# A change to a kernel

A Trainium2 kernel in raw Bass. Each change is traced through the code before it is run; then its result is given, and at the end why.

## The inputs

From the reference program:

~~~python
kernel_name = 'mk_recurrent_d1_jaxref_r8_2ecb94'
~~~

The reference program's inputs, by name, type and shape:

~~~text
L0_attn_hidden_states: float32 [8, 512, 256]
L0_attn_q_a_w: float32 [192, 256]
L0_attn_q_a_ln_w: float32 [192]
L0_attn_q_b_w: float32 [3072, 192]
L0_attn_kv_a_w: float32 [128, 256]
L0_attn_kv_a_ln_w: float32 [64]
L0_attn_kv_b_w: float32 [4096, 64]
L0_attn_o_w: float32 [256, 2048]
L0_ffn_w1: float32 [8, 256, 1024]
L0_ffn_b1: float32 [8, 1024]
L0_ffn_w2: float32 [8, 1024, 256]
L0_ffn_b2: float32 [8, 256]
~~~

## The kernel

This version passes the check below. Parts that the changes do not touch are left out, as marked.

~~~python
from contextlib import ExitStack
import numpy as np
import concourse.bass as bass
from concourse import mybir
FP32 = mybir.dt.float32
FP32R = mybir.dt.float32r
FP16 = mybir.dt.float16
ALU = mybir.AluOpType
ACT = mybir.ActivationFunctionType
P = 128
BATCH, SEQ, DIM = 8, 512, 256
TOKENS = BATCH * SEQ
HEADS, NOPE, ROPE, VDIM = 16, 128, 64, 128
QK = NOPE + ROPE
Q_LORA, KV_LORA = 192, 64
EXPERTS, FF = 8, 1024
CAP = SEQ // EXPERTS
LN_EPS, RMS_EPS = 1e-5, 1e-6
SCALE = QK ** -0.5
ROPE_THETA = 10000.0
TILES = SEQ // P
KD = DIM // P
GROUPS = 4
GH = HEADS // GROUPS
HW = KV_LORA + ROPE
GW = GH * HW
LATENT = Q_LORA + KV_LORA + ROPE
PAIRS = HEADS // 2
UNITS = HEADS * TILES
FT = FF // P
LAG_E, MIX = 1, 13
LAG_H, LAG_L = (4, 5), (6, 7)
MIXED_TURN, PROJECT = 20, 24
LATENT_STEPS, FLIP_STEPS = (5, 13, 21, 29), (19, 27, 35, 39)
LAG_Q = 3
ROPE_STEP, NOPE_STEP, ROTATE_STEP, ADD_STEP = -22, -10, -12, -8
QUERY_H, QUERY_L = -3, -1
TANH_STEP, GATE_STEPS, OUT_STEPS = 44, (46, 50), (17, 18)
BY_TENSOR, BLOCKS = 2, ((0, 3), (3, 6), (6, 10))
BLOCK_STEPS = ((4, 5, 6), (4, 4, 4))
LAST_MIX, LAST_TURN = (2, 3), 5
STORE_HEADS, GATE_HEADS, TOKENS_HEADS, RESIDUAL_HEADS = (5, 6), (7, 8), (10, 11, 12, 13), (14, 15)
P_SCALE = 2.0 ** 12
C_SCALE = 2.0 ** 8
OUT_SCALE = 0.5 / (P_SCALE * C_SCALE)
LW = KV_LORA + 1
NEG = -3.0e38
def fp(ap):
    return ap.bitcast(FP32)
def build(nc, x, q_a_w, q_a_ln, q_b_w, kv_a_w, kv_a_ln, kv_b_w, o_w, w1, b1, w2, b2, cos_t, sin_t, out):
    z_dram = nc.dram_tensor("z_scratch", [TOKENS, DIM], FP32, kind="Internal").ap()
    xt_dram = nc.dram_tensor("xt_scratch", [P, 2, KD, TOKENS], FP32, kind="Internal").ap()
    ctx = ExitStack()
    with ctx:
        def sb(name, shape, dt=FP32, where=ctx):
            return where.enter_context(nc.sbuf_tensor(name, shape, dt))
        bank = [ctx.enter_context(nc.psum_tensor(f"bank{i}", [P, 512], FP32)) for i in range(8)]
        keep = dict(
            ident=sb("ident", [P, P]),
            xs=sb("xs", [P, 2, KD, SEQ], FP32R),
            s_zst=ctx.enter_context(nc.semaphore("z_stored")),
            s_xs=ctx.enter_context(nc.semaphore("tokens_loaded")),
            minus_half=sb("minus_half", [P, TILES]),
            wa_h=sb("wa_h", [P, KD, LATENT], FP32R),
            wa_l=sb("wa_l", [P, KD, LATENT], FP32R),
            wq_h=sb("wq_h", [P, 2, HEADS * HW], FP32R),
            wq_l=sb("wq_l", [P, 2, HEADS * HW], FP32R),
            wo_h=sb("wo_h", [P, PAIRS, DIM], FP32R),
            wo_l=sb("wo_l", [P, PAIRS, DIM], FP32R),
            warm=sb("warm", [P, 1]),
            b1t=sb("b1t", [P, EXPERTS * FT]),
            mask=sb("mask", [P, SEQ]),
            mean_sq=sb("mean_sq", [P, 2, 2]),
            rms=sb("rms", [P, 2, 2]),
        )
        for name in ("rope", "mask_made", "rms_eps_added", "rms_ready", "query_latents_scaled", "keys_normed", "key_products",
                     "latents_scaled", "latents_hi_made", "query_products", "queries_turned", "queries_hi_made",
                     "queries_split", "first_turned", "latents_split", "rope_rows_swapped_even", "rope_rows_swapped_odd"):
            keep["s_" + name] = ctx.enter_context(nc.semaphore(name))
        keep["s_swapped"] = keep["s_rope_rows_swapped_even"], keep["s_rope_rows_swapped_odd"]
        with ExitStack() as early:
            keep.update(
                x_in=sb("x_in", [P, 2, BATCH // 2, DIM], where=early),
                xn=sb("xn", [P, 2, BATCH // 2, DIM], where=early),
                xt_h_even=sb("xt_h_even", [P, KD, P * BATCH], FP32R, early),
                xt_l_even=sb("xt_l_even", [P, KD, P * BATCH], FP32R, early),
                w1_in=sb("w1_in", [P, 2, KD, FF], where=early),
                w2_in=sb("w2_in", [P, FT, DIM], where=early),
                wo_in=sb("wo_in", [P, 2, KD, 2 * VDIM], where=early),
                wqn=sb("wqn", [P, 2, 2, 2 * P], where=early),
                wqr=sb("wqr", [P, 2, 2 * P], where=early),
                wkv=sb("wkv", [P, 2, 2, 2, KV_LORA], where=early),
                wot=sb("wot", [P, 2, DIM], where=early),
                wa_in=sb("wa_in", [P, 3, DIM], where=early),
            )
        keep.update(
            keyt_h=sb("keyt_h", [P, 2, 2, SEQ], FP32R),
            keyt_l=sb("keyt_l", [P, 2, 2, SEQ], FP32R),
            qlt_h=sb("qlt_h", [P, 2, 2, SEQ], FP32R),
            qlt_l=sb("qlt_l", [P, 2, SEQ], FP32R),
            keyt_f=sb("keyt_f", [P, 2, 2, P]),
            cos_turned=sb("cos_turned", [P, SEQ]),
            sin_turned=sb("sin_turned", [P, SEQ]),
            rope_rows=sb("rope_rows", [P, 2, SEQ]),
            rope_swap=sb("rope_swap", [P, 2, SEQ]),
            qt_h=sb("qt_h", [P, 2, 2, SEQ - P], FP32R),
            qt_l=sb("qt_l", [P, 2, 2, SEQ - P], FP32R),
            qt=sb("qt", [P, 2, 2, SEQ]),
            raw=sb("raw", [P, 2, LATENT]),
            q_lat=sb("q_lat", [P, 2, 2 * P]),
            keys=sb("keys", [P, 2, HW + KV_LORA]),
            values=sb("values", [P, 2, KV_LORA]),
            lat=sb("lat", [P, 2 * TILES, 2, LW + 1], FP16),
            cos=sb("cos", [P, TILES, ROPE]),
            sin=sb("sin", [P, TILES, ROPE]),
            turn=sb("turn", [P, 2, ROPE]),
        )
        with ExitStack() as own:
            first = front(nc, own, ctx, bank, keep, x, q_a_w, q_a_ln, q_b_w, kv_a_w, kv_a_ln, kv_b_w, o_w, b1, w1, w2, b2, cos_t,
                          sin_t, xt_dram, z_dram)
        with ExitStack() as own:
            then = attend(nc, own, ctx, bank, keep, xt_dram, z_dram, x, out)
        with nc.Block() as block:
            @block.sync
            def _(sp):
                first["sync"](sp)
                then["sync"](sp)
            @block.gpsimd
            def _(pool):
                first["gpsimd"](pool)
                then["gpsimd"](pool)
            @block.scalar
            def _(act):
                first["scalar"](act)
                then["scalar"](act)
            @block.vector
            def _(dve):
                first["vector"](dve)
                then["vector"](dve)
            @block.tensor
            def _(pe):
                first["tensor"](pe)
                then["tensor"](pe)
def root(pool, keep, copied, done, t):
    rms = keep["rms"][:, t % 2, :]
    pool.wait_ge(*copied)
    pool.tensor_scalar(rms, keep["mean_sq"][:, t % 2, :], RMS_EPS, None, ALU.add).then_inc(keep["s_rms_eps_added"], 1)
    pool.wait_ge(keep["s_rms_eps_added"], done + 1)
    pool.tensor_tensor(rms, rms, keep["minus_half"][:, 0:2], ALU.pow).then_inc(keep["s_rms_ready"], 1)
def scale_queries(engine, keep, done, t):
    raw, q_lat, rms = keep["raw"], keep["q_lat"], keep["rms"][:, t % 2, 0:1]
    engine.wait_ge(keep["s_rms_ready"], done + 1)
    engine.tensor_scalar(q_lat[:, t % 2, 0:Q_LORA], raw[:, t % 2, 0:Q_LORA], rms, None, ALU.mult)
    engine.tensor_scalar(q_lat[:, t % 2, Q_LORA:], raw[:, t % 2, P:Q_LORA], rms, None, ALU.mult) \
        .then_inc(keep["s_query_latents_scaled"], 1)
def normed(engine, keep, done, b, t):
    raw, keys, turn, lat, cos, sin = (keep[n] for n in ("raw", "keys", "turn", "lat", "cos", "sin"))
    rms = keep["rms"][:, t % 2, 1:2]
    engine.wait_ge(keep["s_rms_ready"], done + 1)
    engine.wait_ge(keep["s_latents_hi_made"], done + 1)
    for first in (0, HW):
        engine.tensor_scalar(keys[:, t % 2, first:first + KV_LORA], raw[:, t % 2, Q_LORA:Q_LORA + KV_LORA], rms, None,
                             ALU.mult)
    src = raw[:, t % 2, Q_LORA + KV_LORA:]
    engine.wait_ge(keep["s_keys_normed"], done)
    engine.tensor_tensor(turn[:, 0, :], src, cos[:, t, :], ALU.mult)
    engine.tensor_tensor(turn[:, 1, :].rearrange("p (a f) -> p a f", a=2),
                         src.rearrange("p (a f) -> p a f", a=2)[:, ::-1, :],
                         sin[:, t, :].rearrange("p (a f) -> p a f", a=2), ALU.mult).then_inc(keep["s_key_products"], 1)
    engine.wait_ge(keep["s_key_products"], done + 1)
    engine.tensor_tensor(keys[:, t % 2, KV_LORA:HW], turn[:, 0, :], turn[:, 1, :],
                         ALU.add).then_inc(keep["s_keys_normed"], 1)
    row = b % 2 * TILES + t
    scaled = keep["values"][:, t % 2, :]
    engine.tensor_scalar(scaled, keys[:, t % 2, 0:KV_LORA], C_SCALE, None, ALU.mult).then_inc(keep["s_latents_scaled"], 1)
    engine.wait_ge(keep["s_latents_scaled"], done + 1)
    engine.tensor_copy(lat[:, row, 0, 0:KV_LORA], scaled).then_inc(keep["s_latents_hi_made"], 1)
    engine.wait_ge(keep["s_latents_hi_made"], 1 + done + 1)
    engine.tensor_tensor(lat[:, row, 1, 0:KV_LORA], scaled, lat[:, row, 0, 0:KV_LORA], ALU.subtract) \
        .then_inc(keep["s_latents_split"], 1)
    engine.wait_ge(keep["s_latents_split"], done + 1)
def swap_rope_rows(sp, keep, copied, n, heads=(0, 1)):
    sp.wait_ge(*copied)
    half = ROPE // 2
    for first in (ROPE * hh for hh in heads):
        for a, b in ((first, first + half), (first + half, first)):
            sp.dma_start(keep["rope_swap"][a:a + half, n % 2, :], keep["rope_rows"][b:b + half, n % 2, :]) \
                .then_inc(keep["s_swapped"][n % 2], 16)
def rotate(engine, keep, n):
    rows, swap = keep["rope_rows"][:, n % 2, :], keep["rope_swap"][:, n % 2, :]
    if n >= 2:
        engine.wait_ge(keep["s_queries_split"], 2 * (n - 1))
    engine.wait_ge(keep["s_swapped"][n % 2], 4 * 16 * (n // 2 + 1))
    engine.tensor_tensor(rows, rows, keep["cos_turned"][:, :], ALU.mult)
    engine.tensor_tensor(swap, swap, keep["sin_turned"][:, :], ALU.mult).then_inc(keep["s_query_products"], 1)
def add_rotated(engine, keep, copied, n):
    rows, swap, qt = keep["rope_rows"][:, n % 2, :], keep["rope_swap"][:, n % 2, :], keep["qt"]
    engine.wait_ge(*copied)
    engine.wait_ge(keep["s_query_products"], n + 1)
    if n >= 2:
        engine.wait_ge(keep["s_queries_split"], 2 * (n - 1) + 1)
    engine.tensor_tensor(qt[KV_LORA:, n % 2, 0, :], rows[KV_LORA:], swap[KV_LORA:], ALU.add)         .then_inc(keep["s_first_turned"], 1)
    engine.wait_ge(keep["s_first_turned"], n + 1)
    engine.tensor_tensor(qt[0:ROPE, n % 2, 1, :], rows[0:ROPE], swap[0:ROPE], ALU.add).then_inc(keep["s_queries_turned"], 1)
    engine.wait_ge(keep["s_queries_turned"], n + 1)
def query_hi(act, keep, n, hh):
    act.wait_ge(keep["s_queries_turned"], n + 1)
    act.copy(keep["qt_h"][:, n % 2, hh, :], keep["qt"][:, n % 2, hh, P:]).then_inc(keep["s_queries_hi_made"], 1)
def query_lo(dve, keep, n, hh):
    dve.wait_ge(keep["s_queries_hi_made"], 2 * n + hh + 1)
    dve.tensor_tensor(keep["qt_l"][:, n % 2, hh, :], keep["qt"][:, n % 2, hh, P:], fp(keep["qt_h"][:, n % 2, hh, :]),
                      ALU.subtract).then_inc(keep["s_queries_split"], 1)
def three(pe, ps, a_h, a_l, w_h, w_l, first, last):
    for i, (a, w) in enumerate(((a_h, w_h), (a_h, w_l), (a_l, w_h))):
        ins = pe.matmul(ps, a, w, start=(first and i == 0), stop=(last and i == 2))
    return ins
def latents(pe, keep, ps, x_h, x_l):
    for k in range(KD):
        ins = three(pe, ps[:, 0:LATENT], x_h[k], x_l[k], keep["wa_h"][:, k, :], keep["wa_l"][:, k, :], k == 0,
                    k == KD - 1)
    return ins
def flips(pe, keep, ps, t):
    q_lat, ident = keep["q_lat"], keep["ident"]
    pe.transpose(ps[:, 0:P], q_lat[:, t % 2, 0:P], ident[:, :])
    pe.transpose(ps[:, P:2 * P], q_lat[:, t % 2, P:], ident[:, :])
    pe.transpose(ps[:, 2 * P:3 * P], keep["keys"][:, t % 2, 0:HW], ident[:, :])
    return pe.transpose(ps[:, 3 * P:4 * P], keep["keys"][:, t % 2, KV_LORA:], ident[:, :])
def queries(pe, keep, ps, b, j, which):
    cols = slice((2 * j + which) * P, (2 * j + which + 1) * P)
    wq_h, wq_l = keep["wq_h"], keep["wq_l"]
    qlt_h, qlt_l = keep["qlt_h"][:, b % 2], keep["qlt_l"][:, b % 2, :]
    pairs = ((wq_h[:, 0, cols], qlt_h[:, 0, :]), (wq_l[:, 0, cols], qlt_h[:, 0, :]), (wq_h[:, 0, cols], qlt_l),
             (wq_h[:, 1, cols], qlt_h[:, 1, :]), (wq_l[:, 1, cols], qlt_h[:, 1, :]))
    for i, (w, a) in enumerate(pairs):
        ins = pe.matmul(ps[:, :], w, a, start=(i == 0), stop=(i == len(pairs) - 1))
    return ins
def copy_latents(act, keep, ps, t):
    q_lat, mean_sq = keep["q_lat"], keep["mean_sq"]
    act.copy(keep["raw"][:, t % 2, :], ps[:, 0:LATENT])
    act.activation(q_lat[:, t % 2, 0:Q_LORA], ps[:, 0:Q_LORA], ACT.Square, scale=float(Q_LORA) ** -0.5,
                   accum_out=mean_sq[:, t % 2, 0:1])
    return act.activation(q_lat[:, t % 2, Q_LORA:], ps[:, Q_LORA:Q_LORA + KV_LORA], ACT.Square,
                          scale=float(KV_LORA) ** -0.5, accum_out=mean_sq[:, t % 2, 1:2])
def copy_flips(act, keep, ps, b, t):
    cols = slice(t * P, (t + 1) * P)
    act.copy(keep["qlt_h"][:, b % 2, :, cols], ps[:, 0:2 * P].rearrange("p (a c) -> p a c", a=2))
    keys = ps[:, 2 * P:].rearrange("p (a c) -> p a c", a=2)
    if t == 0:
        act.copy(keep["keyt_f"][:, b % 2, :, :], keys)
    return act.copy(keep["keyt_h"][:, b % 2, :, cols], keys)
def copy_rope(act, keep, ps, n):
    return act.copy(keep["rope_rows"][:, n % 2, :], ps[:, :])
def copy_nope(act, keep, ps, n):
    act.copy(keep["qt"][0:KV_LORA, n % 2, 0, :], ps[0:KV_LORA, :])
    return act.copy(keep["qt"][ROPE:, n % 2, 1, :], ps[ROPE:, :])
def low_flips(dve, keep, ps, b, t):
    cols = slice(t * P, (t + 1) * P)
    qlt_h, keyt_h = keep["qlt_h"][:, b % 2], keep["keyt_h"][:, b % 2, :, cols]
    dve.tensor_tensor(keep["qlt_l"][:, b % 2, cols], ps[:, 0:P], fp(qlt_h[:, 0, cols]), ALU.subtract)
    dve.tensor_tensor(qlt_h[64:P, 1, cols], ps[64:P, P:2 * P], fp(qlt_h[64:P, 1, cols]), ALU.subtract)
    return dve.tensor_tensor(keep["keyt_l"][:, b % 2, :, cols], ps[:, 2 * P:].rearrange("p (a c) -> p a c", a=2),
                             fp(keyt_h), ALU.subtract)
def front(nc, own, ctx, bank, keep, x, q_a_w, q_a_ln, q_b_w, kv_a_w, kv_a_ln, kv_b_w, o_w, b1, w1, w2, b2, cos_t, sin_t,
          xt_dram, z_dram):
    def sb(name, shape, dt=FP32):
        return own.enter_context(nc.sbuf_tensor(name, shape, dt))
    def sem(name):
        return ctx.enter_context(nc.semaphore(name))
    ident, minus_half, xs, s_xs, s_zst = (keep[n] for n in ("ident", "minus_half", "xs", "s_xs", "s_zst"))
    HALVES = 2
    UNIT = BATCH // HALVES
    NORMS = TILES * HALVES
    QUARTER = P * BATCH
    PW = 2 * HW
    x_in, xn, w1_in, w2_in, wo_in = (keep[n] for n in ("x_in", "xn", "w1_in", "w2_in", "wo_in"))
    wqn, wqr, wkv, wot, wa_in = (keep[n] for n in ("wqn", "wqr", "wkv", "wot", "wa_in"))
    stats = sb("stats", [P, 2, UNIT, 6])
    mean_var = sb("mean_var", [P, 2, UNIT, 2])
    rstd = sb("rstd", [P, 2, UNIT])
    xt_h = keep["xt_h_even"], sb("xt_h_odd", [P, KD, QUARTER], FP32R)
    xt_l = keep["xt_l_even"], sb("xt_l_odd", [P, KD, QUARTER], FP32R)
    q_ln = sb("q_ln", [P, 2])
    kv_ln = sb("kv_ln", [P, KV_LORA])
    b2_in = sb("b2_in", [P, 2, DIM])
    w1_h, w1_l = sb("w1_h", [P, KD, FF], FP32R), sb("w1_l", [P, KD, FF], FP32R)
    w2_h, w2_l = sb("w2_h", [P, FT, DIM], FP32R), sb("w2_l", [P, FT, DIM], FP32R)
    gelu = sb("gelu", [P, 2, CAP * BATCH])
    act_h = sb("act_h", [P, 3, CAP * BATCH], FP32R)
    act_l = sb("act_l", [P, 3, CAP * BATCH], FP32R)
    z = sb("z", [P, TILES, DIM])
    b1_in = z[0:EXPERTS * FT, 0, 0:P]
    up, down = bank[0:3], bank[3:5]
    WORK = (5, 6, 7)
    LAG = 2
    GAINS, PAIR_LOADS = 4, 16 * 8
    s_x = [sem("x_loaded_even"), sem("x_loaded_odd")]
    s_pair = [sem("pair_weights_loaded_even"), sem("pair_weights_loaded_odd")]
    s_gains = sem("gains_loaded")
    s_bias = sem("bias_loaded")
# ... lines 300 to 325 left out
    BY_SCALAR = ("turn", "bias", "latent", "table", "rope", "nope")
    STEPS = EXPERTS * FT
    jobs = [("norm", (q, k)) for q in range(HALVES) for k in range(KD)] + [("bias", 0)]
    FIRST = len(jobs)
# ... lines 330 to 339 left out
    PARTS_AT = 61
    ROTATE_AT = {59: 0, 61: 1}
# ... lines 342 to 351 left out
    def left(n):
        return (s_work_hi, n + 1) if jobs[n][0] in BY_SCALAR else (s_work_free, freed[n])
    def norm_steps(first):
        return {2 * FT * (q // HALVES - 1) + first + q % HALVES: q for q in range(HALVES, NORMS)}
    STATS_AT, ROOT_AT, NORM_AT = norm_steps(3), norm_steps(4), norm_steps(5)
    GAIN_AT = {step_of["query", p] - 3: p for p in range(PAIRS)}
# ... lines 358 to 361 left out
    def w1_split(s):
        e, k = divmod(s - W1_SPLIT, FT)
        return (e + 1, k) if 0 <= e < EXPERTS - 1 else None
    def w2_splits(s):
        e, i = divmod(s - W2_SPLIT, FT)
        return (e + 1, (2 * i, 2 * i + 1)) if 0 <= i < FT // 2 and 0 <= e < EXPERTS - 1 else (0, ())
    def quarter(q):
        return q // HALVES % 2
    def unit_cols(q):
        return slice(q % HALVES * UNIT * P, (q % HALVES + 1) * UNIT * P)
# ... lines 372 to 379 left out
    def sync(sp):
        def load_x(q):
            if q >= 2:
                sp.wait_ge(s_xn, q - 1)
            sp.dma_start(x_in[:, q % 2], x_rows[:, q // HALVES, q % HALVES * UNIT:(q % HALVES + 1) * UNIT]) \
                .then_inc(s_x[q % 2], 16)
        def load_pair(p):
            if p >= 2:
                sp.wait_ge(s_work, number["output", p - 2] + 1)
            odd, heads = p % 2, slice(2 * p, 2 * p + 2)
            sp.dma_start(wo_in[:, odd], o_rows[:, :, p * 2 * VDIM:(p + 1) * 2 * VDIM]).then_inc(s_pair[odd], 16)
            for to, cols in ((slice(0, Q_LORA), slice(0, Q_LORA)), (slice(Q_LORA, 2 * P), slice(P, Q_LORA))):
                sp.dma_start(wqn[:, odd, :, to], q_b_rows[0:NOPE, heads, cols]).then_inc(s_pair[odd], 16)
                for hh in range(2):
                    sp.dma_start(wqr[hh * ROPE:(hh + 1) * ROPE, odd, to], q_b_rows[NOPE:QK, 2 * p + 1 - hh, cols]) \
                        .then_inc(s_pair[odd], 16)
            sp.dma_start(wkv[:, odd], kv_b_rows[:, heads]).then_inc(s_pair[odd], 16)
        def load_w1(e):
            if e >= 2:
                sp.wait_ge(s_w1s, FT * (e - 1))
            sp.dma_start(w1_in[:, e % 2], w1_rows[:, e]).then_inc(s_w1[e % 2], 16)
        def load_w2(e):
            if e >= 1:
                sp.wait_ge(s_w2s, FT * e)
            sp.dma_start(w2_in[:, :, :], w2_rows[:, e]).then_inc(s_w2, 16)
        def load_b2(e):
            if e >= 2:
                sp.wait_ge(s_z, HALVES * (e - 1))
            sp.dma_start(b2_in[:, e % 2, :], b2[e, :].unsqueeze(0).to_broadcast([P, DIM])) \
                .then_inc(s_b2[e % 2], 16)
        def store_tokens(t):
            sp.wait_ge(*left(number["norm", (HALVES * t + HALVES - 1, KD - 1)]))
            for part, xt in enumerate((xt_h, xt_l)):
                for k in range(KD):
                    sp.dma_start(xt_cols[:, part, k, t], fp(xt[t % 2][:, k]).rearrange("p (b c) -> p b c", c=P)) \
                        .then_inc(s_xt[t % 2], 16)
        def load_first_tokens():
            sp.wait_ge(s_xt[0], 16 * 2 * KD * 2)
            sp.wait_ge(s_xt[1], 16 * 2 * KD)
            for part in range(2):
                sp.dma_start(fp(xs[:, part, :, 0:SEQ - P]), xt_dram[:, part, :, 0:SEQ - P]).then_inc(s_xs, 16)
        def store_z(e):
            sp.wait_ge(s_z, 2 * (e + 1))
            for o in range(2):
                sp.dma_start(z_rows[o][:, e], z[o * CAP:(o + 1) * CAP, :, :]).then_inc(s_zst, 16)
# ... lines 425 to 437 left out
        for e in range(EXPERTS):
# ... lines 439 to 454 left out
            if e == EXPERTS - 2:
                sp.wait_ge(s_w1s, FT * (EXPERTS - 1))
                for i, table in enumerate((cos_t, sin_t)):
                    rows = keep["rope_rows"][:, i, :].rearrange("p (t h f) -> p t h f", t=TILES, h=2)
                    for hh in range(2):
                        sp.dma_start(rows[:, :, hh, :], table.rearrange("(t p) f -> p t f", p=P)).then_inc(s_tables, 16)
            if e == EXPERTS - 1:
                swap_rope_rows(sp, keep, (s_work_hi, number["rope", 0] + 1), 0)
# ... lines 463 to 465 left out
                for part in range(2):
                    for k in range(KD):
                        sp.dma_start(fp(xs[:, part, k, :]), xt_dram[:, part, k, SEQ:2 * SEQ]).then_inc(s_xs, 16)
                sp.wait_ge(s_w1s, FT * EXPERTS)
                swap_rope_rows(sp, keep, (s_work_hi, number["rope", 1] + 1), 1)
# ... lines 471 to 481 left out
    def gpsimd(pool):
        def root_of_variance(q):
            pool.wait_ge(s_var, q + 1)
            pool.tensor_scalar(rstd[:, q % 2], mean_var[:, q % 2, :, 1], LN_EPS, None, ALU.add).then_inc(s_eps, 1)
            pool.wait_ge(s_eps, q + 1)
            pool.tensor_tensor(rstd[:, q % 2], rstd[:, q % 2], minus_half[:, 0:UNIT], ALU.pow).then_inc(s_rstd, 1)
        def gain(p):
            pool.wait_ge(s_gains, 16 * GAINS)
            pool.wait_ge(s_pair[p % 2], PAIR_LOADS * (p // 2 + 1))
            w = wkv[:, p % 2].rearrange("p h v r -> p (h v) r")
            pool.tensor_tensor(w, w, kv_ln[:, :].unsqueeze(1).to_broadcast([P, 4, KV_LORA]),
                               ALU.mult).then_inc(s_gain, 1)
        def split_w1(e, k):
            pool.wait_ge(s_w1h, FT * e + k + 1)
            cols = slice(k * P, (k + 1) * P)
            pool.tensor_tensor(w1_l[:, :, cols], w1_in[:, e % 2, :, cols], fp(w1_h[:, :, cols]), ALU.subtract) \
                .then_inc(s_w1s, 1)
# ... lines 499 to 509 left out
        pool.wait_ge(s_mask, 1)
        pool.affine_select(out=mask[:, SEQ - P:], in_=mask[:, SEQ - P:], compare_op=ALU.is_ge, fill=NEG, base=0,
                           pattern=[[-1, P]], channel_multiplier=1).then_inc(s_mask, 1)
        pool.sem_inc(keep["s_latents_hi_made"], 1)
# ... lines 514 to 533 left out
    def scalar(act):
# ... lines 535 to 547 left out
        def split_w1(e, k):
            act.wait_ge(s_w1[e % 2], 16 * (e // 2 + 1))
            cols = slice(k * P, (k + 1) * P)
            act.copy(w1_h[:, :, cols], w1_in[:, e % 2, :, cols]).then_inc(s_w1h, 1)
        def split_w2(e, k):
            act.wait_ge(s_w2, 16 * (e + 1))
            if e > 0:
                act.wait_ge(s_down, FT * (e - 1) + k + 1)
            act.copy(w2_h[:, k, :], w2_in[:, k, :]).then_inc(s_w2h, 1)
        def take(n):
            kind, at = jobs[n]
            ps = bank[home_of[n]]
            act.wait_ge(s_work, n + 1)
            if kind == "norm":
                q, k = at
                if q % HALVES == 0 and k == 0 and q // HALVES >= 2:
                    act.wait_ge(s_xt[q // HALVES % 2], 16 * 2 * KD)
                ins = act.copy(xt_h[quarter(q)][:, k, unit_cols(q)], ps[:, :])
            elif kind == "turn":
                ins = act.copy(wot[:, :, :], ps[:, :].rearrange("p (h n) -> p h n", h=2))
            elif kind == "query":
                act.wait_ge(s_gains, 16 * GAINS)
# ... lines 570 to 574 left out
            elif kind == "down":
                ins = act.copy(keep["wa_h"][:, at, :], ps[:, 0:LATENT])
            elif kind == "latent":
                ins = copy_latents(act, keep, ps, at)
# ... lines 579 to 581 left out
            elif kind == "table":
                act.wait_ge(s_xt[0], 16 * 2 * KD * 2)
                act.wait_ge(s_w1s, FT * (EXPERTS - 1))
                ins = act.copy(keep["sin_turned" if at else "cos_turned"][:, :], ps[:, :])
            elif kind == "rope":
                ins = copy_rope(act, keep, ps, at)
# ... lines 588 to 590 left out
            else:
                ins = act.copy(keep["b1t"][:, :], ps[:, 0:EXPERTS * FT])
            ins.then_inc(s_work_hi, 1)
        act.wait_ge(s_const, 3)
# ... lines 595 to 623 left out
        def statistics(q):
            dve.wait_ge(s_x[q % 2], 16 * (q // 2 + 1))
            for b in range(UNIT):
                ins = dve.bn_stats(stats[:, q % 2, b, :], x_in[:, q % 2, b, :])
            ins.then_inc(s_stats, 1)
            dve.wait_ge(s_stats, q + 1)
            for b in range(UNIT):
                ins = dve.bn_aggr(mean_var[:, q % 2, b, :], stats[:, q % 2, b, :])
            ins.then_inc(s_var, 1)
        def normalise(q):
            if q >= 2:
                dve.wait_ge(s_work, number["norm", (q - 2, KD - 1)] + 1)
            dve.wait_ge(s_var, q + 1)
            dve.wait_ge(s_rstd, q + 1)
            for b in range(UNIT):
                ins = dve.tensor_scalar(xn[:, q % 2, b, :], x_in[:, q % 2, b, :], mean_var[:, q % 2, b, 0:1],
                                        rstd[:, q % 2, b:b + 1], ALU.subtract, ALU.mult)
            ins.then_inc(s_xn, 1)
# ... lines 642 to 665 left out
        def split_w2(e, k):
            dve.wait_ge(s_w2h, FT * e + k + 1)
            dve.tensor_tensor(w2_l[:, k, :], w2_in[:, k, :], fp(w2_h[:, k, :]), ALU.subtract).then_inc(s_w2s, 1)
# ... lines 669 to 718 left out
    def tensor(pe):
        def make(n):
# ... lines 721 to 766 left out
            elif kind == "table":
                pe.wait_ge(s_tables, 4 * 16)
                for t in range(TILES):
                    cols = slice(t * P, (t + 1) * P)
                    ins = pe.transpose(ps[:, cols], keep["rope_rows"][:, at, cols], ident[:, :])
            elif kind in ("rope", "nope"):
                pe.wait_ge(*left(number["flip", TILES - 1]))
                ins = queries(pe, keep, ps, 0, at, kind == "nope")
            elif kind == "down":
                pe.wait_ge(s_small, 16 * 4)
                for i, rows in enumerate((P, P, ROPE)):
                    ins = pe.transpose(ps[:, i * P:i * P + rows], wa_in[0:rows, i, at * P:(at + 1) * P],
                                       ident[0:rows, 0:rows])
            else:
                pe.wait_ge(s_bias, 16)
# ... lines 782 to 791 left out
                    if k == 0 and e % 2 == 0 and e > 0:
                        pe.wait_ge(*left(number["norm", (HALVES * (e // 2) + HALVES - 1, KD - 1)]))
                    pe.wait_ge(s_w1s, s + 1)
                    if s >= 3:
                        pe.wait_ge(s_gelu, s - 2)
                    ps = up[s % 3][:, :].rearrange("p (b c) -> p b c", c=CAP)
                    parts = [xt[e // 2 % 2].rearrange("p k (b c) -> p k b c", c=P)[:, :, :, e % 2 * CAP:
                                                                                       (e % 2 + 1) * CAP]
                             for xt in (xt_h, xt_l)]
                    n = 0
                    for d in range(KD):
                        for w, xx in ((w1_h, parts[0]), (w1_l, parts[0]), (w1_h, parts[1])):
                            ins = pe.matmul(ps, w[:, d, k * P:(k + 1) * P], xx[:, d], start=(n == 0),
                                            stop=(n == 3 * KD - 1))
                            n += 1
                    ins.then_inc(s_up, 1)
                    for n in at_step[s]:
                        make(n)
                if k >= LAG:
                    j = k - LAG
                    pe.wait_ge(s_act, FT * e + j + 1)
                    pe.wait_ge(s_w2s, FT * e + j + 1)
                    if j == 0 and e > 0:
                        pe.wait_ge(s_z, 2 * e)
                    for t in range(TILES):
                        ps = down[t // 2][:, t % 2 * DIM:(t % 2 + 1) * DIM]
                        cols = slice(t * P, (t + 1) * P)
                        for i, (a, w) in enumerate(((act_h, w2_h), (act_h, w2_l), (act_l, w2_h))):
                            ins = pe.matmul(ps, a[:, (FT * e + j) % 3, cols], w[:, j, :],
                                            start=(j == 0 and i == 0 and t % 2 == 0),
                                            stop=(j == FT - 1 and i == 2 and t % 2 == 1))
                    ins.then_inc(s_down, 1)
    return dict(sync=sync, gpsimd=gpsimd, scalar=scalar, vector=vector, tensor=tensor)
def attend(nc, own, ctx, bank, keep, xt_dram, z_dram, x, out):
    def sb(name, shape, dt=FP32):
        return own.enter_context(nc.sbuf_tensor(name, shape, dt))
    def sem(name):
        return ctx.enter_context(nc.semaphore("attention_" + name))
    ident, xs, s_xs = keep["ident"], keep["xs"], keep["s_xs"]
    SPAN = sum(range(1, TILES + 1))
    START = [sum(range(1, t + 1)) for t in range(TILES)]
    PARTS = slice(0, START[TILES - 1] * P), slice(START[TILES - 1] * P, SPAN * P)
    mask = keep["mask"]
    lat = keep["lat"]
    keyt_h, keyt_l, keyt_f = keep["keyt_h"], keep["keyt_l"], keep["keyt_f"]
    qt_h, qt_l, qt = keep["qt_h"], keep["qt_l"], keep["qt"]
    neg_max = sb("neg_max", [P, 4])
    probs = sb("probs", [P, 2, SPAN * P])
    inv_sums = sb("inv_sums", [P, 4, TILES])
    split = sb("split", [P, 2, 2, SPAN * P], FP16)
    turned = sb("turned", [P, 4, 2 * SPAN, P], FP16)
    mixed = sb("mixed", [P, 2, TILES, 2 * KV_LORA])
    mt_h = sb("mt_h", [P, 2, SEQ], FP32R)
    mt_l = sb("mt_l", [P, 2, SEQ], FP32R)
    gate = sb("gate", [P, TILES, DIM])
    aside = sb("aside", [P, TILES, DIM])
    score_bank, out_bank, mix_bank = bank[0:2], bank[2:4], bank[4]
    WORK = (5, 6, 7)
    s_gate = sem("gate_loaded")
    s_tanh = sem("tanh_ready")
    s_gated = sem("gate_ready")
    s_residual = sem("residual_loaded")
    s_projected = sem("output_projected")
    s_out = sem("output_gated_and_bank_free")
    s_result = sem("result_ready")
    s_last = sem("last_half_ready")
    s_stored = sem("result_stored")
    s_scores = sem("score_bank_ready")
    s_scores_free = sem("score_bank_free")
    s_probs = sem("probs_ready")
    s_hi = sem("probs_hi_made")
    s_lo = sem("probs_lo_made")
    s_hi_turned = [sem("probs_hi_turned_even"), sem("probs_hi_turned_odd")]
    s_lo_turned = [sem("probs_lo_turned_even"), sem("probs_lo_turned_odd")]
    s_mix = sem("head_mixed")
    s_inv = sem("inverse_sums_ready")
    s_mix_free = sem("mix_bank_free")
    s_work = sem("work_bank_ready")
    s_work_hi = sem("work_bank_copied_by_scalar")
    s_work_free = sem("work_bank_free")
    BY_SCALAR = ("latent", "rope", "nope")
    jobs = []
    timed = []
    for b in range(BATCH):
        for j in range(PAIRS):
            if b > 0 or j > 1:
                first = UNITS * b + 2 * TILES * j
                timed += [(max(first + ROPE_STEP, 0), ("rope", b, j)), (first + NOPE_STEP, ("nope", b, j))]
        if b > 0:
            timed += [(UNITS * (b - 1) + s, ("latent", b, t)) for t, s in enumerate(LATENT_STEPS)]
            timed += [(UNITS * (b - 1) + s, ("flip", b, t)) for t, s in enumerate(FLIP_STEPS)]
        timed += [(UNITS * b + 2 * TILES * j + MIXED_TURN, ("mixedT", b, j)) for j in range(PAIRS)
                  if (b, j) != (BATCH - 1, PAIRS - 1)]
    HEAD_COUNT = BATCH * HEADS
    BY_DMA = HEAD_COUNT - BY_TENSOR
# ... lines 887 to 890 left out
    STEPS = UNITS * BATCH + OUT_STEPS[-1] + 1
# ... lines 892 to 899 left out
    def left(n):
        return (s_work_hi, n + 1) if jobs[n][0] in BY_SCALAR else (s_work_free, freed[n])
    def head_of(s, first):
        h, rest = divmod(s - first, TILES)
        return divmod(h, 2) if rest == 0 and 2 <= h < HEAD_COUNT else None
    def pair_at(s, first):
        n, rest = divmod(s - first, 2 * TILES)
        return n if rest == 0 and 2 <= n < BATCH * PAIRS else None
    def keys_of(t):
        return (t + 1) * P
    def home(t):
        return slice(START[t] * P, START[t + 1] * P if t + 1 < TILES else SPAN * P)
    def head_at(s, first):
        h = (s - first) // TILES
        return h if (s - first) % TILES == 0 and 0 <= h < HEAD_COUNT else None
    def mixing_at(s):
        h = head_at(s, MIX)
        if h is not None and h < BY_DMA:
            return h
        return BY_DMA + LAST_MIX.index(s - UNITS * BATCH) if s - UNITS * BATCH in LAST_MIX else None
    def mix_home(h):
        return mix_bank if h < BY_DMA else score_bank[h - BY_DMA]
    def project_at(s):
        n = (s - PROJECT) // (2 * TILES)
        return divmod(n, PAIRS) if (s - PROJECT) % (2 * TILES) == 0 and 0 <= n < BATCH * PAIRS else None
    def sync(sp):
        for half in range(2):
            sp.sem_inc(s_hi_turned[half], 16)
            sp.sem_inc(s_lo_turned[half], 16)
        def load_tokens(b, piece):
            sp.wait_ge(s_work, number["latent", b - 1, TILES - 1] + 1)
            part, k = divmod(piece, KD)
            sp.dma_start(fp(xs[:, part, k, :]), xt_dram[:, part, k, b * SEQ:(b + 1) * SEQ]).then_inc(s_xs, 16)
        def half_rows(of, b, half):
            first = b * SEQ + half * SEQ // 2
            return of[first:first + SEQ // 2, :].rearrange("(t p) d -> p t d", p=P)
        def swap(n, heads=(0, 1)):
            if n < BATCH * PAIRS:
                swap_rope_rows(sp, keep, (s_work_hi, number["rope", n // PAIRS, n % PAIRS] + 1), n, heads)
        sp.wait_ge(keep["s_zst"], 32 * EXPERTS)
        for n in (2, 3):
            swap(n)
        for b in range(BATCH):
            for h in range(HEADS):
                n = HEADS * b + h
                if n < BY_DMA:
# ... lines 946 to 949 left out
                    if n % 2 == 0 and n >= 2:
                        swap(n // 2 + 3, (1,))
                    sp.wait_ge(s_lo, 4 + 2 * (n + 1))
                    sp.dma_start_transpose(turned[:, h % 4, SPAN:2 * SPAN, :], split[:, h % 2, 1, :]) \
                        .then_inc(s_lo_turned[h % 2], 16)
                    if n % 2 == 1:
                        swap((n + 7) // 2, (0,))
                if h in STORE_HEADS and b > 0:
                    half = STORE_HEADS.index(h)
# ... lines 959 to 966 left out
                if h in TOKENS_HEADS and b + 2 < BATCH:
                    load_tokens(b + 2, TOKENS_HEADS.index(h))
                if h in RESIDUAL_HEADS:
                    half = RESIDUAL_HEADS.index(h)
                    sp.wait_ge(s_gated, 2 * (b + 1))
                    sp.dma_start(aside[:, 2 * half:2 * half + 2, :], half_rows(x, b, half)) \
                        .then_inc(s_residual, 16)
        for half in range(2):
            sp.wait_ge(*((s_last, 1) if half else (s_result, 2 * BATCH - 1)))
            sp.dma_start(half_rows(out, BATCH - 1, half), gate[:, 2 * half:2 * half + 2, :]).then_inc(s_stored, 16)
        sp.wait_ge(s_xs, 32 + 64 * (BATCH - 1))
        sp.wait_ge(s_stored, 32 * BATCH)
    def gpsimd(pool):
        for s in range(STEPS):
            n = pair_at(s, ROTATE_STEP)
            if n is not None:
                rotate(pool, keep, n)
            n = pair_at(s, ADD_STEP)
            if n is not None:
                add_rotated(pool, keep, (s_work_hi, number["nope", n // PAIRS, n % PAIRS] + 1), n)
            for n in at_step[s]:
                kind, b, at = jobs[n]
                if kind == "latent":
                    root(pool, keep, (s_work_hi, n + 1), TILES * b + at, at)
                    if b >= 2:
                        pool.wait_ge(s_mix, 4 + HEADS * (b - 1))
                    normed(pool, keep, TILES * b + at, b, at)
            b = s // UNITS
            if s % UNITS in OUT_STEPS and b > 0 and s < STEPS - 1:
                half = OUT_STEPS.index(s % UNITS)
                pool.wait_ge(s_residual, 32 * b)
                pool.wait_ge(s_out, 2 * b + half + 1)
                rows = slice(2 * half, 2 * half + 2)
                pool.tensor_tensor(gate[:, rows, :], gate[:, rows, :], aside[:, rows, :],
                                   ALU.add).then_inc(s_result, 1)
                pool.wait_ge(s_result, 2 * (b - 1) + half + 1)
    def scalar(act):
        def take(n):
            kind, b, at = jobs[n]
            ps = bank[home_of[n]]
            act.wait_ge(s_work, n + 1)
            if kind == "latent":
                ins = copy_latents(act, keep, ps, at)
            elif kind == "flip":
                ins = copy_flips(act, keep, ps, b, at)
            elif kind == "rope":
                pair = PAIRS * b + at
                act.wait_ge(keep["s_queries_turned"], pair - 1)
                ins = copy_rope(act, keep, ps, pair)
            elif kind == "nope":
                pair = PAIRS * b + at
                act.wait_ge(keep["s_queries_split"], 2 * (pair - 1))
                act.wait_ge(s_scores, TILES * (2 * (pair - 2) + 1) + 1)
                ins = copy_nope(act, keep, ps, pair)
            elif kind == "probsT":
                h, (lo, hi) = b, BLOCKS[at]
                act.wait_ge(s_mix, h + 1)
                ins = act.activation(turned[:, h % 4, lo:hi, :],
                                     ps[:, 0:(hi - lo) * P].rearrange("p (a c) -> p a c", c=P), ACT.Copy,
                                     scale=P_SCALE)
            else:
                ins = act.copy(mt_h[:, at % 2, :], ps[:, :])
            ins.then_inc(s_work_hi, 1)
        act.activation(keep["warm"][:, :], keep["minus_half"][:, 0:1], ACT.Exp)
        for s in range(STEPS):
            u = s - LAG_E
            if 0 <= u < UNITS * BATCH:
                h, t = u // TILES, u % TILES
                act.wait_ge(s_scores_free, 2 + u + 1)
                span = probs[:, h % 2, home(t)]
                act.activation(span, span, ACT.Exp, scale=-1.0, bias=neg_max[:, t:t + 1]).then_inc(s_probs, 1)
            for n in at_step[s]:
                take(n)
            if head_of(s, QUERY_H):
                n, hh = head_of(s, QUERY_H)
                if n >= 2:
                    act.wait_ge(s_scores, TILES * (2 * (n - 2) + hh + 1))
                query_hi(act, keep, n, hh)
            for part, cols in enumerate(PARTS):
                h = head_at(s, LAG_H[part])
                if h is not None and h < BY_DMA:
                    act.wait_ge(s_probs, 4 + TILES * h + TILES - 1 + part)
                    act.wait_ge(s_hi_turned[h % 2], 16 * (h // 2 + 1))
                    act.activation(split[:, h % 2, 0, cols], probs[:, h % 2, cols], ACT.Copy, scale=P_SCALE) \
                        .then_inc(s_hi, 1)
            if s % UNITS == TANH_STEP:
                act.wait_ge(s_gate, 32 * (s // UNITS + 1))
                act.activation(aside[:, :, :], gate[:, :, :], ACT.Tanh, scale=0.5).then_inc(s_tanh, 1)
    def vector(dve):
        def take(n):
            kind, b, at = jobs[n]
            ps = bank[home_of[n]]
            dve.wait_ge(s_work_hi, n + 1)
            if kind == "flip":
                ins = low_flips(dve, keep, ps, b, at)
# ... lines 1062 to 1074 left out
        for s in range(STEPS):
            if s < UNITS * BATCH:
                h, t = s // TILES, s % TILES
                N = keys_of(t)
# ... lines 1079 to 1081 left out
                dve.wait_ge(s_probs, s + 1)
                dve.tensor_tensor_reduce(out=probs[:, h % 2, home(t)], in0=score_bank[s % 2][:, 0:N],
                                         in1=mask[:, SEQ - N:SEQ], scale=-SCALE, scalar=-NEG,
                                         op0=ALU.add, op1=ALU.min, accum_out=neg_max[:, t:t + 1]) \
                    .then_inc(s_scores_free, 1)
# ... lines 1087 to 1096 left out
            if h is not None:
# ... lines 1098 to 1100 left out
                dve.wait_ge(s_inv, h + 1)
                pair, half = h // 2 % 2, h % 2
                dve.tensor_tensor(mixed[:, pair, :, half * KV_LORA:(half + 1) * KV_LORA],
                                  heads[:, :, 0:KV_LORA],
                                  inv_sums[:, h % 4, :].unsqueeze(2).to_broadcast([P, TILES, KV_LORA]),
                                  ALU.mult).then_inc(s_mix_free, 1)
            if head_of(s, QUERY_L):
                query_lo(dve, keep, *head_of(s, QUERY_L))
            for part, cols in enumerate(PARTS):
                h = head_at(s, LAG_L[part])
# ... lines 1111 to 1115 left out
            if s % UNITS in GATE_STEPS:
                half = GATE_STEPS.index(s % UNITS)
                dve.wait_ge(s_tanh, s // UNITS + 1)
                rows = slice(2 * half, 2 * half + 2)
                dve.scalar_tensor_tensor(gate[:, rows, :], aside[:, rows, :], 1.0, gate[:, rows, :], ALU.add,
                                         ALU.mult).then_inc(s_gated, 1)
            if s % UNITS in OUT_STEPS and s >= UNITS:
                b, half = s // UNITS, OUT_STEPS.index(s % UNITS)
                dve.wait_ge(s_projected, 2 * (b - 1) + half + 1)
                dve.wait_ge(s_gated, 2 * b)
                rows = slice(2 * half, 2 * half + 2)
                dve.tensor_tensor(gate[:, rows, :], out_bank[half][:, :].rearrange("p (t d) -> p t d", d=DIM),
                                  gate[:, rows, :], ALU.mult).then_inc(s_out, 1)
                if (b, half) == (BATCH, 1):
                    dve.wait_ge(s_out, 2 * b + half + 1)
                    dve.wait_ge(s_residual, 32 * b)
                    dve.tensor_tensor(gate[:, rows, :], gate[:, rows, :], aside[:, rows, :], ALU.add) \
                        .then_inc(s_last, 1)
    def tensor(pe):
# ... lines 1135 to 1163 left out
        for s in range(STEPS):
            if s < UNITS * BATCH:
                b, h, t = s // UNITS, s // TILES % HEADS, s % TILES
                n, hh = s // (2 * TILES), h % 2
                if t == 0:
                    pe.wait_ge(keep["s_queries_turned"], n + 1)
                elif t == 1:
                    pe.wait_ge(keep["s_queries_split"], 2 * n + hh + 1)
                pe.wait_ge(s_scores_free, s + 1)
                N = keys_of(t)
                rows = slice((t - 1) * P, t * P)
                if t == 0:
                    ins = pe.matmul(score_bank[s % 2][:, 0:P], qt[:, n % 2, hh, 0:P], keyt_f[:, b % 2, hh, :],
                                    start=True, stop=True)
                else:
                    ins = three(pe, score_bank[s % 2][:, 0:N], qt_h[:, n % 2, hh, rows], qt_l[:, n % 2, hh, rows],
                                keyt_h[:, b % 2, hh, 0:N], keyt_l[:, b % 2, hh, 0:N], True, True)
                ins.then_inc(s_scores, 1)
# ... lines 1182 to 1221 left out
_INS = ["L0_attn_hidden_states", "L0_attn_q_a_w", "L0_attn_q_a_ln_w", "L0_attn_q_b_w", "L0_attn_kv_a_w",
        "L0_attn_kv_a_ln_w", "L0_attn_kv_b_w", "L0_attn_o_w", "L0_ffn_w1", "L0_ffn_b1", "L0_ffn_w2", "L0_ffn_b2"]
def rope_tables():
    f32 = np.float32
    inv_freq = f32(1.0) / f32(ROPE_THETA) ** (np.arange(0, ROPE, 2, dtype=f32) / f32(ROPE))
    angle = np.outer(np.arange(SEQ, dtype=f32), inv_freq.astype(f32)).astype(f32)
    cos, sin = np.cos(angle), np.sin(angle)
    return (np.concatenate([cos, cos], axis=-1).astype(f32), np.concatenate([-sin, sin], axis=-1).astype(f32))
def kernel(**inputs):
# ... lines 1231 to 1236 left out
    args = [nc.dram_tensor(f"in_{n}", a.shape, mybir.dt.from_np(a.dtype), kind="ExternalInput").ap()
            for n, a in arrays.items()]
    out = nc.dram_tensor("out", (TOKENS, DIM), FP32, kind="ExternalOutput").ap()
    build(nc, *args, out)
    r = run_bass_kernel_spmd(nc, [{f"in_{n}": a for n, a in arrays.items()}], core_ids=[0])
    return r.results[0]["out"].reshape(BATCH, SEQ, DIM)
~~~

## The check

Each version is built for the chip and then run in the instruction-level simulator with its race detector on. The run must end, and the outputs must be finite and agree with the reference within bounds. A version can fail by a data race, a semaphore race, a deadlock, NaN or inf, wrong values, a read of memory that it has not written, or a refusal by the build. The simulator fills memory that was never written with NaN and refuses most reads of bytes that still belong to an earlier tile.

## Change 1, to the kernel above

~~~diff
--- before.py
+++ after.py
@@ -31,10 +31,10 @@
 LAG_E, MIX = 1, 13
 LAG_H, LAG_L = (4, 5), (6, 7)
 MIXED_TURN, PROJECT = 20, 24
-LATENT_STEPS, FLIP_STEPS = (5, 13, 21, 29), (19, 27, 35, 39)
+LATENT_STEPS, FLIP_STEPS = (9, 17, 21, 29), (19, 27, 35, 39)
 LAG_Q = 3
 ROPE_STEP, NOPE_STEP, ROTATE_STEP, ADD_STEP = -22, -10, -12, -8
-QUERY_H, QUERY_L = -3, -1
+QUERY_H, QUERY_L = -4, -2
 TANH_STEP, GATE_STEPS, OUT_STEPS = 44, (46, 50), (17, 18)
 BY_TENSOR, BLOCKS = 2, ((0, 3), (3, 6), (6, 10))
 BLOCK_STEPS = ((4, 5, 6), (4, 4, 4))
@@ -75,9 +75,10 @@
         )
         for name in ("rope", "mask_made", "rms_eps_added", "rms_ready", "query_latents_scaled", "keys_normed", "key_products",
                      "latents_scaled", "latents_hi_made", "query_products", "queries_turned", "queries_hi_made",
-                     "queries_split", "first_turned", "latents_split", "rope_rows_swapped_even", "rope_rows_swapped_odd"):
+                     "queries_split", "first_turned", "latents_split", "rope_rows_swapped_0", "rope_rows_swapped_1",
+                     "rope_rows_swapped_2"):
             keep["s_" + name] = ctx.enter_context(nc.semaphore(name))
-        keep["s_swapped"] = keep["s_rope_rows_swapped_even"], keep["s_rope_rows_swapped_odd"]
+        keep["s_swapped"] = [keep[f"s_rope_rows_swapped_{home}"] for home in range(3)]
         with ExitStack() as early:
             keep.update(
                 x_in=sb("x_in", [P, 2, BATCH // 2, DIM], where=early),
@@ -179,22 +180,27 @@
     engine.tensor_tensor(lat[:, row, 1, 0:KV_LORA], scaled, lat[:, row, 0, 0:KV_LORA], ALU.subtract) \
         .then_inc(keep["s_latents_split"], 1)
     engine.wait_ge(keep["s_latents_split"], done + 1)
+def rope_home(keep, n):
+    if n % 3 == 2:
+        return keep["third_rows"][:, 0, :], keep["third_rows"][:, 1, :]
+    return keep["rope_rows"][:, n % 3, :], keep["rope_swap"][:, n % 3, :]
 def swap_rope_rows(sp, keep, copied, n, heads=(0, 1)):
     sp.wait_ge(*copied)
     half = ROPE // 2
+    rows, swap = rope_home(keep, n)
     for first in (ROPE * hh for hh in heads):
         for a, b in ((first, first + half), (first + half, first)):
-            sp.dma_start(keep["rope_swap"][a:a + half, n % 2, :], keep["rope_rows"][b:b + half, n % 2, :]) \
-                .then_inc(keep["s_swapped"][n % 2], 16)
+            sp.dma_start(swap[a:a + half], rows[b:b + half]) \
+                .then_inc(keep["s_swapped"][n % 3], 16)
 def rotate(engine, keep, n):
-    rows, swap = keep["rope_rows"][:, n % 2, :], keep["rope_swap"][:, n % 2, :]
+    rows, swap = rope_home(keep, n)
     if n >= 2:
         engine.wait_ge(keep["s_queries_split"], 2 * (n - 1))
-    engine.wait_ge(keep["s_swapped"][n % 2], 4 * 16 * (n // 2 + 1))
+    engine.wait_ge(keep["s_swapped"][n % 3], 4 * 16 * (n // 3 + 1))
     engine.tensor_tensor(rows, rows, keep["cos_turned"][:, :], ALU.mult)
     engine.tensor_tensor(swap, swap, keep["sin_turned"][:, :], ALU.mult).then_inc(keep["s_query_products"], 1)
 def add_rotated(engine, keep, copied, n):
-    rows, swap, qt = keep["rope_rows"][:, n % 2, :], keep["rope_swap"][:, n % 2, :], keep["qt"]
+    (rows, swap), qt = rope_home(keep, n), keep["qt"]
     engine.wait_ge(*copied)
     engine.wait_ge(keep["s_query_products"], n + 1)
     if n >= 2:
@@ -249,7 +255,7 @@
         act.copy(keep["keyt_f"][:, b % 2, :, :], keys)
     return act.copy(keep["keyt_h"][:, b % 2, :, cols], keys)
 def copy_rope(act, keep, ps, n):
-    return act.copy(keep["rope_rows"][:, n % 2, :], ps[:, :])
+    return act.copy(rope_home(keep, n)[0], ps[:, :])
 def copy_nope(act, keep, ps, n):
     act.copy(keep["qt"][0:KV_LORA, n % 2, 0, :], ps[0:KV_LORA, :])
     return act.copy(keep["qt"][ROPE:, n % 2, 1, :], ps[ROPE:, :])
@@ -836,6 +842,7 @@
     keyt_h, keyt_l, keyt_f = keep["keyt_h"], keep["keyt_l"], keep["keyt_f"]
     qt_h, qt_l, qt = keep["qt_h"], keep["qt_l"], keep["qt"]
     neg_max = sb("neg_max", [P, 4])
+    keep["third_rows"] = sb("third_rows", [P, 2, SEQ])
     probs = sb("probs", [P, 2, SPAN * P])
     inv_sums = sb("inv_sums", [P, 4, TILES])
     split = sb("split", [P, 2, 2, SPAN * P], FP16)
@@ -1011,7 +1018,8 @@
                 ins = copy_flips(act, keep, ps, b, at)
             elif kind == "rope":
                 pair = PAIRS * b + at
-                act.wait_ge(keep["s_queries_turned"], pair - 1)
+                if pair > 2:
+                    act.wait_ge(keep["s_queries_turned"], pair - 2)
                 ins = copy_rope(act, keep, ps, pair)
             elif kind == "nope":
                 pair = PAIRS * b + at
~~~

### Trace

1. Hunks in order.
   - Constants: `LATENT_STEPS` (5,13,21,29) becomes (9,17,21,29). `QUERY_H, QUERY_L` go from -3, -1 to -4, -2.
   - Semaphores: the even/odd swap pair becomes three, and `keep["s_swapped"]` becomes a list of three.
   - `rope_home`: n%3 of 0 or 1 picks `rope_rows`/`rope_swap`, and 2 picks the two halves of `third_rows`.
   - `swap_rope_rows`, `rotate`, `add_rotated`, `copy_rope`: they use that home, with the count `4 * 16 * (n // 3 + 1)`.
   - `attend`: new `third_rows` [128, 2, 512] FP32, allocated after `neg_max`.
   - Scalar `rope`: the wait for `pair - 1` turned pairs becomes `pair - 2`, skipped for pair 2.

2. Latent order. The old sequence of latents and flips is L0 5, L1 13, F0 19, L2 21, F1 27, L3 29, F2 35, F3 39. The new one is L0 9, L1 17, F0 19, and the rest unchanged. The relative order is the same, so the reuse of `raw`, `q_lat` and `keys` slot t%2 (L2 after F0, L3 after F1) is as before. Other jobs fall at steps 2 mod 8 (rope), 6 mod 8 (nope) and 4 mod 8 (mixedT), apart from the `probsT` jobs and the last mixedT, which come after every latent and flip, so no step collides. Bank homes and `freed` are computed in omitted lines from the job list. `left(n)` looks the counts up by number, so a moved job carries its own waits.

3. Can the later latent stop the pool? For b >= 2 it waits `s_mix >= 4 + HEADS * (b - 1)`. The last head of batch b-2 is 16(b-1)-1, whose mixing step is 64(b-1)-4+13, local step 9. Formerly the pool reached this wait at step 5, now at 9, so it waits less. The pool's next rotate is at local step 12. At step 17 the pool does L1 and then the gate addition. That addition needs `s_out` from vector, which needs `s_projected`; neither printed wait refers to pool work on L1. The result store is at head 5, step 20 or later. No cycle appears.

4. `QUERY_H`. Head h is copied at scalar step 4h-4. For pair n, hh=0, this is 8n-4, and `add_rotated(n)` sits at pool step 8n-8. Pair 1: scalar step 4, pool add in front. Pair 2: scalar 12, pool 8. Last pair 63: 500 against 496. Overwriting `qt_h` is held by `s_scores >= TILES * (2(n-2)+hh+1)`, all four scores of head h-4. At step 12 that is 4 scores, long issued.

5. `QUERY_L`. Vector step 4h-2 waits for `2n+hh+1` copies, made at scalar step 4h-4. Overwriting `qt_l` has no direct score wait, but the scalar copy counted there has waited for the scores of head h-4. The order is transitive. In `add_rotated(n)`, `2(n-1)+1` splits need `query_lo(n-1,0)` at vector step 8n-10, ahead of 8n-8. `nope` at 8n-10 needs `query_lo(n-2,1)` at 8n-14. No circle.

6. Rows of a home. Does `copy_rope(n)` overwrite rows of pair n-3 still in use? `s_queries_turned >= n-2` means pairs 0..n-3 are turned. Pair 3: at least 1, pair 0, home 0. Pair 4: at least 2, home 1. Pair 5: at least 3, pair 2, home 2. Pair 63: at least 61, pair 60, home 0. The increment is on the second addition, and the pool waited for `s_first_turned` between the two, so both reads are complete. The DMA's reads of `rows` ended before `rotate`, which waits for all four. Closed by that count.

7. Swap halves. The DMA into `swap` waits for `s_work_hi` of rope n, whose scalar copy waited for pair n-3. Thus the earlier additions have finished reading. The row ranges are 0:32, 32:64, 64:96, 96:128, so `rotate` reads nothing unwritten. The slices are 2-D APs with partitions in dim 0, and 128 or 32 rows are legal.

8. Swap counts. Each pair posts 4 DMAs of 16. Home 0: pair 0 to 64, pair 3 to 128. Home 2: pair 2 to 64, pair 5 to 128. Split swaps: head 1 issues `(1+7)//2 = 4`, half 0; head 2 issues `2//2+3 = 4`, half 1; head 3 issues 5, half 0. All give 64 per pair. Can increments of pair n+3 fill the wait of pair n? They need rope n+3 copied, which needs n+1 turned pairs, hence `rotate(n)` is past its wait. The Trainium skill warns of shared DMA counts when two transfers are in flight toward different waits; here only one pair's set is in flight per semaphore. No race of that kind.

9. Bytes. Front's own tensors: 288 + 16384 + 8 + 256 + 2048 + 16384 + 16384 + 4096 + 12288 + 4096 = 72232. Attend before: 16+10240+64+10240+20480+4096+8192+4096+4096 = 61520. With 4096 more, 65616, below front's total, so the peak does not grow.

10. Overlay of `third_rows`. It takes own-offset 32..4128, over `stats`, `mean_var`, `rstd` and the start of `xt_h_odd`. Its first write is scalar `copy_rope` for pair 2 at attend step 0. Front's matmul reads of `xt_h_odd` precede it: scalar waits `s_work`, and the Trainium skill's TensorE page states that matmuls complete in program order. The statistics users feed the norm jobs, also earlier.

11. One reader remains: the DMA `store_tokens(3)` reads `xt_h_odd`. The old scalar wait for pair 2 was `queries_turned >= 1`; the new one has none. Is an order lost? Attend's `head_of` starts at h=2, so `query_hi` for heads 0 and 1 must be issued in front's scalar part, and `query_hi(0, .)` waits `s_queries_turned >= 1`. The same queue has passed that wait before attend. The old vector write of `probs` at offset 32, at step 0, needed that store finished too, and vector waits for `tokens_stored` itself, ahead of its steps. Whether the store is placed before `queries_turned >= 1` is left to omitted sync lines. The removed wait is redundant, as far as printed lines show.

12. Other shifted overlays. `probs` 4128..14368 now reaches `xt_l_odd`, stored under the same semaphore as `xt_h_odd`. `split` lies over `xt_l_odd`, `q_ln`, `kv_ln`, `b2_in` and `w1_h`. `turned` lies over `w1_h`, `w1_l`, `w2_h` and a little of `w2_l`. `gate` and `aside` lie over `gelu`, `act_h` and `act_l`. Apart from the stores and from `b2_in`, which vector reads for `z` ahead of its `s_scores_free` increments, these are last read by PE or by engines whose results PE waited for (such as `s_w1s`, `s_w2s`, `s_act`). `z` starts at 68160, above attend's end at 65632, so its stores stay untouched.

13. Names. `third_rows` enters `keep` while `attend` is built, before the `Block` bodies run, and front only handles pairs 0 and 1. Only one semaphore is added.

14. Weighing. The riskiest access is the scalar write of `third_rows` at attend step 0 over `xt_h_odd`; it closes by front's `query_hi` wait and `s_work`. The home reuse closes by `pair - 2`. What remains is doubt about omitted ordering lines. The forecast is a pass.

Verdict before the run: it passes the check (chance of passing: 86 in 100).

### Result

The version passed the check. It also gave the right result on a Trainium2 chip.

## Why change 1 passed

A near version failed with a semaphore race:

~~~text
SemaphoreRace: SP (I-281) increments semaphore 117:rope_rows_swapped_even from 128 to 144 and is not ordered after Pool (I-1703)'s wait for it >= 128, which can be met by SP (I-261) (incremented it to 80), SP (I-262) (incremented it to 96), SP (I-263) (incremented it to 112), SP (I-264) (incremented it to 128) and also by SP (I-262) (incremented it to 96), SP (I-263) (incremented it to 112), SP (I-264) (incremented it to 128) and this update: on hardware the wait may pass after either.
~~~

From that version to this one:

~~~diff
--- before.py
+++ after.py
@@ -32,5 +32,5 @@
 LAG_H, LAG_L = (4, 5), (6, 7)
 MIXED_TURN, PROJECT = 20, 24
-LATENT_STEPS, FLIP_STEPS = (9, 15, 21, 27), (19, 27, 35, 39)
+LATENT_STEPS, FLIP_STEPS = (9, 17, 21, 29), (19, 27, 35, 39)
 LAG_Q = 3
 ROPE_STEP, NOPE_STEP, ROTATE_STEP, ADD_STEP = -22, -10, -12, -8
@@ -76,7 +76,8 @@
         for name in ("rope", "mask_made", "rms_eps_added", "rms_ready", "query_latents_scaled", "keys_normed", "key_products",
                      "latents_scaled", "latents_hi_made", "query_products", "queries_turned", "queries_hi_made",
-                     "queries_split", "first_turned", "latents_split", "rope_rows_swapped_even", "rope_rows_swapped_odd"):
+                     "queries_split", "first_turned", "latents_split", "rope_rows_swapped_0", "rope_rows_swapped_1",
+                     "rope_rows_swapped_2"):
             keep["s_" + name] = ctx.enter_context(nc.semaphore(name))
-        keep["s_swapped"] = keep["s_rope_rows_swapped_even"], keep["s_rope_rows_swapped_odd"]
+        keep["s_swapped"] = [keep[f"s_rope_rows_swapped_{home}"] for home in range(3)]
         with ExitStack() as early:
             keep.update(
@@ -191,10 +192,10 @@
         for a, b in ((first, first + half), (first + half, first)):
             sp.dma_start(swap[a:a + half], rows[b:b + half]) \
-                .then_inc(keep["s_swapped"][n % 2], 16)
+                .then_inc(keep["s_swapped"][n % 3], 16)
 def rotate(engine, keep, n):
     rows, swap = rope_home(keep, n)
     if n >= 2:
         engine.wait_ge(keep["s_queries_split"], 2 * (n - 1))
-    engine.wait_ge(keep["s_swapped"][n % 2], 4 * 16 * (n // 2 + 1))
+    engine.wait_ge(keep["s_swapped"][n % 3], 4 * 16 * (n // 3 + 1))
     engine.tensor_tensor(rows, rows, keep["cos_turned"][:, :], ALU.mult)
     engine.tensor_tensor(swap, swap, keep["sin_turned"][:, :], ALU.mult).then_inc(keep["s_query_products"], 1)
~~~

The riskiest place is the completion count of the swap DMAs. With three row homes, `copy_rope` for pair n now waits only for `pair - 2` turned pairs.

The near version kept two semaphores, indexed `n % 2`. Pair 4's copy then needed only pairs 0 and 1 turned. Its swap could raise the even semaphore from 128 to 144 while Pool's `rotate(2)` still waited for 128, and it was not ordered after all the increments that this wait counts. That matches the message: SP (I-281) against Pool (I-1703), where I-261 to I-264 are likely pair 2's DMAs.

The passing version has `.then_inc(keep["s_swapped"][n % 3], 16)` and the wait `4 * 16 * (n // 3 + 1)`. The next pair on a semaphore is n+3. Its copy waits for n+1 turned pairs, so pair n is turned and `rotate(n)` has passed its wait. In the kernel before the change, the `pair - 1` wait protected `n % 2` in the same way: pair n+2 needed n+1 turned pairs.

The message supplies the race rule. The Trainium skill's DMA page gives the hardware reason: two DMAs in flight on one semaphore can fill a wait before the earlier one's data has landed. The near version on a chip: not run. The latent steps also differ between the two versions, but the message names only the swap semaphore.

The trace in hindsight. The forecast was right. Step 8 decided it: it asked whether pair n+3 could fill pair n's wait and closed that with n+1 turned pairs. Step 6 gave the matching closure for the rows.

Step 12 is false where it says "`gate` and `aside` lie over `gelu`, `act_h` and `act_l`". `gate` begins at 57440 and `gelu` ends at 55872, so those two lie over `act_h` and `act_l` only; `mt_h` and `mt_l` cover `gelu`. Its "now reaches `xt_l_odd`" is also wrong as news: `probs` lay at 32..10272 before the change and already reached `xt_l_odd`, which begins at 8480. Step 2 places every rope job at 2 mod 8, but pair 2's is clamped by `max(first + ROPE_STEP, 0)` to step 0, as step 10 says; no collision with a latent or flip step follows.

Step 11 rested on left-out scalar and sync lines for front's `query_hi` and for where the store is placed. Step 2 rested on the left-out `freed` and bank homes. The pass reports no fault in the overlay or the moved steps on the checked run.

To carry over. When a buffer ring grows and the reuse wait is loosened to match, check that the DMA completion semaphores rotate with the same period, or that other waits still order the next use's DMA after the increments counted, so that an increment for the next use cannot fill a wait still pending in place of an increment that the wait counts.
